# A change to a kernel

A Trainium2 kernel in raw Bass. Each change is traced through the code before it is run; then its result is given, and at the end why.

## The inputs

From the reference program:

~~~python
kernel_name = 'mk_flamingo_gated_d4_seqx_r4_5fc337'
~~~

The reference program's inputs, by name, type and shape:

~~~text
x: float32 [4, 512, 512]
ctx_512: float32 [4, 512, 128]
g_xattn: float32 [4]
g_ffn: float32 [4]
L0_xattn_W_k: float32 [128, 128]
L0_xattn_b_k: float32 [128]
L0_xattn_ln_gamma: float32 [512]
L0_xattn_ln_beta: float32 [512]
L0_ffn_W_syn: float32 [2048, 512]
L0_ffn_b_syn: float32 [2048]
L0_ffn_W_out: float32 [512, 2048]
L0_ffn_b_out: float32 [512]
L0_ffn_gamma: float32 [512]
L0_ffn_beta: float32 [512]
L1_xattn_Wq: float32 [128, 128]
L1_xattn_Wk: float32 [128, 128]
L1_xattn_gamma_raw: float32 []
L1_ffn_weight: float32 [512, 512]
L1_ffn_scale_weight: float32 [512]
L1_ffn_bias: float32 [512]
L2_xattn_Wq: float32 [2048, 512]
L2_xattn_w_kc_q: float32 [16, 128, 384]
L2_xattn_w_kc_kv: float32 [16, 128, 128]
L2_xattn_W_qr: float32 [16, 384, 64]
L2_xattn_W_kr: float32 [16, 128, 64]
L2_xattn_Wo: float32 [512, 2048]
L2_ffn_select_weight: float32 [8, 512, 8]
L2_ffn_select_mean_diff: float32 [8, 512]
L2_ffn_imp_center: float32 [8]
L2_ffn_imp_slope: float32 [8]
L2_ffn_lora_update: float32 [8, 512, 8]
L2_ffn_lora_degen: float32 [8, 512, 8]
L2_ffn_bias_w: float32 [8, 512]
L2_ffn_debias_w: float32 [8, 512]
L3_xattn_Wq: float32 [512, 512]
L3_xattn_Wkv_expand: float32 [1024, 128]
L3_xattn_Wout: float32 [512, 512]
L3_ffn_gate_w: float32 [2, 512]
L3_ffn_w_gate: float32 [2, 2048, 512]
L3_ffn_w_up: float32 [2, 2048, 512]
L3_ffn_w_down: float32 [2, 512, 2048]
~~~

## The kernel

This version passes the check below. Parts that the changes do not touch are left out, as marked.

~~~python
import math
from contextlib import ExitStack
import numpy as np
import concourse.bass as bass
from concourse import mybir
F32 = mybir.dt.float32
F32R = mybir.dt.float32r
I32 = mybir.dt.int32
ALU = mybir.AluOpType
ACT = mybir.ActivationFunctionType
AX = mybir.AxisListType
P = 128
B, S, D, DC = 4, 512, 512, 128
TILES = B * S // P
TB = S // P
C = D // P
HID = 2048
# ... lines 18 to 20 left out
LN_EPS = 1e-5
class InOrder:
    def __init__(self, eng, sem):
        self.eng, self.sem, self.base, self.n = eng, sem, 0, 0
    def __call__(self, instruction):
        self.n += 1
        instruction.then_inc(self.sem, 1)
        self.eng.wait_ge(self.sem, self.base + self.n)
    def later(self, instruction):
        self.n += 1
        instruction.then_inc(self.sem, 1)
    def enter(self, i, per):
        outer = (self.base, self.n)
        self.base, self.n = self.base + self.n + i * per, 0
        return outer
    def leave(self, outer, turns, per):
        assert self.n == per, f"{self.sem}: {self.n} steps a turn, not {per}"
        self.base, self.n = outer[0], outer[1] + turns * per
def program(nc, inp, out, stages=8):
    ctx = ExitStack()
    with ctx:
        sems = {}
        def sem(name):
            if name not in sems:
                sems[name] = ctx.enter_context(nc.semaphore(name))
            return sems[name]
        def sb(name, shape, dt=F32, where=ctx):
            return where.enter_context(nc.sbuf_tensor(name, shape, dt))
        ps = ctx.enter_context(nc.psum_tensor("ps", [P, 8, BANK], F32))
        X_rows = sb("X_rows", [P, TILES, ROW])
        X = X_rows[:, :, 0:D]
# ... lines 52 to 54 left out
        minus_half = sb("minus_half", [P, TB])
# ... lines 56 to 66 left out
        def plain(eng):
            eng.sem_inc(sem("plain"), 1)
        def end_stage(eng, n):
            eng.drain().then_inc(sem("stage_done"), 1)
            eng.wait_ge(sem("stage_done"), 4 * (n + 1))
        def ln_turn(s, i):
            return B * "abcdefgh".index(s) + i
        def norm_vector(dve, k, s, i):
# ... lines 75 to 77 left out
            for j in range(TB):
                (k.later if j < TB - 1 else k)(dve.bn_aggr(ln_mv[:, j, :], ln_stats[:, j, :]))
            dve.tensor_scalar(ln_var[:, :], ln_mv[:, :, 1], LN_EPS, None, ALU.add).then_inc(sem("ln_var"), 1)
            dve.wait_ge(sem("ln_rstd"), ln_turn(s, i) + 1)
            for j in range(TB):
                dve.tensor_scalar(xn[:, j, :], X[:, i * TB + j, :], ln_mv[:, j, 0:1], ln_rstd[:, j:j + 1],
                                  ALU.subtract, ALU.mult).then_inc(sem("ln_xn"), 1)
            dve.wait_ge(sem("ln_xn"), TB * (ln_turn(s, i) + 1))
            for j in range(TB):
                dve.wait_ge(sem("ln_xT_hi"), TB * ln_turn(s, i) + j + 1)
                q = slice(j * P, (j + 1) * P)
# ... lines 89 to 91 left out
        def norm_pool(pool, s, i):
            pool.wait_ge(sem("ln_var"), ln_turn(s, i) + 1)
            pool.tensor_tensor(ln_rstd[:, :], ln_var[:, :], minus_half[:, :], ALU.pow).then_inc(sem("ln_rstd"), 1)
# ... lines 95 to 101 left out
        def norm_scalar(act, s, i):
            for j in range(TB):
# ... lines 104 to 160 stand in the diff
            return lambda name, shape, dt=F32: sb(name, shape, dt, stack[stage])
        m = mem("A")
# ... lines 163 to 166 left out
        a_bk = m("a_bk", [P, 1])
        a_gamma, a_beta = m("a_gamma", [P, S]), m("a_beta", [P, S])
        a_kvT = m("a_kvT", [P, S])
        a_kvT_hi, a_kvT_lo = m("a_kvT_hi", [P, S], F32R), m("a_kvT_lo", [P, S], F32R)
        a_kv_hi, a_kv_lo = m("a_kv_hi", [P, TB, DC], F32R), m("a_kv_lo", [P, TB, DC], F32R)
        a_oT_hi, a_oT_lo = m("a_oT_hi", [P, S], F32R), m("a_oT_lo", [P, S], F32R)
        a_sim = m("a_sim", [P, 2, S])
        a_st = m("a_st", [P, 2, 16])
        m("a_pad", [P, C * HID + 2 * HID - A_WORDS])
        b_raw_syn, b_raw_out = m("b_raw_syn", [P, C * HID]), m("b_raw_out", [P, C * HID])
# ... lines 177 to 183 stand in the diff
        b_y = m("b_y", [P, D])
        b_hT_hi, b_hT_lo = m("b_hT_hi", [P, HC, P], F32R), m("b_hT_lo", [P, HC, P], F32R)
        b_rows = m("b_rows", [P, 3, D])
        b_st = m("b_st", [P, 16])
        b_tk = m("b_tk", [P, 8, TB])
        stack["B"].close()
# ... lines 190 to 196 stand in the diff
        c_w = m("c_w", [P, 2, DC])
        c_w_hi, c_w_lo = m("c_w_hi", [P, 2, DC], F32R), m("c_w_lo", [P, 2, DC], F32R)
        c_qk_hi, c_qk_lo = m("c_qk_hi", [P, 2, S], F32R), m("c_qk_lo", [P, 2, S], F32R)
        c_sim = m("c_sim", [P, TB, S])
# ... lines 201 to 207 stand in the diff
        d_w = m("d_w", [P, C, D])
        d_w_hi, d_w_lo = m("d_w_hi", [P, C, D], F32R), m("d_w_lo", [P, C, D], F32R)
        d_rows = m("d_rows", [P, 2, D])
# ... lines 211 to 292 left out
        def _(sp):
            for name in ("e_blob_used", "e_blob_used", "e_ctx_used", "e_g_used0", "e_g_used1", "g_ctx_used", "e_mg", "e_pair_kept0", "e_pair_kept1"):
                sp.sem_inc(sem(name), 1)
            sp.sem_inc(sem("qk_ps"), QK_AHEAD)
# ... lines 297 to 308 left out
                    sp.dma_start(dst, src).then_inc(sem("b_in"), 16)
            if stages > 1:
                sp.wait_ge(sem("stage_done"), 4)
                for dst, src in ((b_bsyn[:, :], inp["b_syn"]), (b_rows[:, 0, :], inp["b_out"]),
                                 (b_rows[:, 1, :], inp["ffn_gamma"]), (b_rows[:, 2, :], inp["ffn_beta"])):
                    sp.dma_start(dst, src.partition_broadcast(P)).then_inc(sem("b_rows_in"), 16)
            if stages > 2:
                sp.wait_ge(sem("stage_done"), 8)
# ... lines 317 to 320 left out
                sp.wait_ge(sem("stage_done"), 12)
# ... lines 322 to 325 left out
                sp.wait_ge(sem("stage_done"), 16)
# ... lines 327 to 358 left out
                sp.wait_ge(sem("stage_done"), 20)
# ... lines 360 to 365 left out
                sp.wait_ge(sem("stage_done"), 24)
# ... lines 367 to 373 left out
            if stages > 7:
                sp.wait_ge(sem("stage_done"), 28)
# ... lines 376 to 392 left out
                sp.wait_ge(sem("h_scattered"), 16 * TILES)
# ... lines 394 to 400 left out
            sp.wait_ge(sem("x_out"), 16 * TILES)
        @block.gpsimd
        def _(pool):
# ... lines 404 to 406 left out
            k(pool.memset(minus_half[:, :], -0.5))
            pool.affine_select(out=ident[:, :], in_=ident[:, :], compare_op=ALU.not_equal, fill=1.0, base=0,
                               pattern=[[-1, P]], channel_multiplier=1).then_inc(sem("consts"), 1)
# ... lines 410 to 427 stand in the diff
                    if name == "g":
                        k(pool.memset(g_mask[:, :], 0.0))
                        pool.affine_select(out=g_mask[:, :], in_=g_mask[:, :], compare_op=ALU.is_ge, fill=NEG, base=0,
                                           pattern=[[-1, P]], channel_multiplier=1).then_inc(sem("g_mask"), 1)
# ... lines 432 to 440 stand in the diff
                pool.affine_select(out=h_before[:, :], in_=h_before[:, :], compare_op=ALU.is_gt, fill=0.0, base=0,
                                   pattern=[[1, P]], channel_multiplier=-1).then_inc(sem("h_pool"), 1)
                pool.wait_ge(sem("h_route"), 1)
                pool.tensor_tensor(h_r[:, 1, :], h_r[:, 0, :], minus_half[:, 0:1].broadcast_to([P, TILES]), ALU.pow).then_inc(sem("h_pool"), 1)
                pool.wait_ge(sem("h_route"), 4)
                for n in range(TILES):
# ... lines 447 to 449 left out
                for s in range(H_SLOTS):
                    pool.wait_ge(sem("ln_var"), ln_turn("h", s) + 1)
                    pool.tensor_tensor(ln_rstd[:, :], ln_var[:, :], minus_half[:, :], ALU.pow).then_inc(sem("ln_rstd"), 1)
# ... lines 453 to 464 left out
        def _(act):
# ... lines 466 to 468 left out
            act.activation(a_ctx_hi[:, :], a_ctxT[:, :], ACT.Copy).then_inc(sem("weights_hi"), 1)
# ... lines 470 to 484 stand in the diff
                                   accum_out=a_st[:, j % 2, 10:11]).then_inc(sem("a_exp"), 1)
            end_stage(act, 0)
# ... lines 487 to 493 stand in the diff
                            act.wait_ge(sem("b_y_ps"), n - 1)
                        for q in range(4):
                            act.wait_ge(sem("b_hT_ps"), n * 4 + q + 1)
                            act.activation(b_hT[j % 2][0][:, 4 * q:4 * q + 4, :], ps[:, q, :].rearrange("p (c t) -> p c t", c=4),
                                           ACT.Copy).then_inc(sem("b_hT_hi"), 1)
                end_stage(act, 1)
            if stages > 2:
                act.wait_ge(sem("stage_in"), 48)
                act.activation(c_ctx_hi[:, :], c_ctxT[:, :], ACT.Copy).then_inc(sem("weights_hi"), 1)
                act.activation(c_w_hi[:, :, :], c_w[:, :, :], ACT.Copy).then_inc(sem("weights_hi"), 1)
                act.activation(c_g[:, 1:2], c_g[:, 0:1], ACT.Exp, scale=-1.0).then_inc(sem("c_g"), 1)
                with act.Fori(0, B) as i:
                    norm_scalar(act, "c", i)
                    for w in range(2):
                        act.wait_ge(sem("c_qk_ps"), i * 2 + w + 1)
                        act.activation(c_qk_hi[:, w, :], ps[:, 2 + w, :], ACT.Copy).then_inc(sem("c_qk_hi"), 1)
                    for j in range(TB):
                        act.wait_ge(sem("c_sim_ps"), i * TB + j + 1)
                        act.activation(c_sim[:, j, :], ps[:, 4 + j % 2, :], ACT.Copy, scale=SIM1_SCALE).then_inc(sem("c_sim"), 1)
# ... lines 513 to 519 stand in the diff
                act.activation(d_w_hi[:, :, :], d_w[:, :, :], ACT.Copy).then_inc(sem("weights_hi"), 1)
                with act.Fori(0, B) as i:
                    norm_scalar(act, "d", i)
                end_stage(act, 3)
            if stages > 4:
                def e_qk_scalar(turn, d):
                    u = d % 2
                    for w in range(2):
                        act.wait_ge(sem("qk_ps"), QK_AHEAD + turn * E_BODY + d * 2 + w + 1)
                        act.activation(e_qk_hi[:, u, w, :], ps[:, 2 + w, :], ACT.Copy).then_inc(sem("qk_hi"), 1)
                def e_exp_scalar(h, a, t):
                    act.wait_ge(sem("score_max"), h * TB + t + 1)
                    act.activation(e_p[:, a, t, :], ps[:, t % 2, :], ACT.Exp, bias=e_st[:, a, t:t + 1],
                                   accum_out=e_st[:, a, 4 + t:5 + t]).then_inc(sem("exp"), 1)
                def e_head_scalar(turn, hh, tail=False):
                    h = turn * E_BODY + hh
                    for what, t in E_STEPS:
                        if what == "scores" and not (tail and hh == E_BODY - 1):
                            e_exp_scalar(h + 1, (hh + 1) % 2, t)
                        if what == "turned":
                            act.wait_ge(sem("pT_ps"), h * TB + t + 1)
                            act.activation(e_pT_hi[:, t, :], ps[:, 2 + t % 2, :], ACT.Copy).then_inc(sem("pT_hi"), 1)
# ... lines 542 to 544 left out
                    act.activation(e_cT_hi[:, hh % 2, :], ps[:, 1, :], ACT.Copy).then_inc(sem("head_hi"), 1)
                with act.Fori(0, E_HEADS // 4) as i:
                    for v in range(2):
                        for u in range(2):
                            n = (2 * i + v) * 2 + u
                            act.wait_ge(sem("e_u_ps"), n + 1)
                            act.activation(e_u[:, u, :], ps[:, 0, 0:E_R], ACT.Copy).then_inc(sem("e_u"), 1)
# ... lines 552 to 554 left out
                            act.activation(e_qkw[:, v, 0, 0:4 * P].rearrange("p (c n) -> p c n", c=C)[:, :, u * E_R:(u + 1) * E_R],
                                           ps[:, 1, 0:C * E_R].rearrange("p (c n) -> p c n", c=C), ACT.Copy).then_inc(sem("e_mg_hi"), 1)
                            act.activation(e_g[:, v, 0, u * D:(u + 1) * D], ps[:, 2, :], ACT.Copy).then_inc(sem("e_mg_hi"), 1)
                        act.wait_ge(sem(f"e_blob_in{v}"), 32 * (i + 1))
                        act.activation(e_qkw[:, v, 0, 4 * P:5 * P], e_wkr[:, v, :], ACT.Copy).then_inc(sem("e_wkr_hi"), 1)
                with act.Fori(0, B) as i:
                    norm_scalar(act, "e", i)
                    act.wait_ge(sem("e_kvr"), i + 1)
                    act.activation(e_kvr_hi[:, :, :], e_kvr[:, :, :], ACT.Copy).then_inc(sem("e_kvr_hi"), 1)
                    act.wait_ge(sem("e_kT_ps"), i + 1)
                    act.activation(e_kT_hi[:, :], ps[:, 2, :], ACT.Copy).then_inc(sem("e_kT_hi"), 1)
# ... lines 566 to 576 left out
            if stages > 5:
                act.wait_ge(sem("stage_in"), 192)
                act.activation(f_w_hi[:, :, :], f_w[:, :, :], ACT.Copy).then_inc(sem("weights_hi"), 1)
                act.activation(f_d_hi[:, :], f_d[:, :], ACT.Copy).then_inc(sem("weights_hi"), 1)
                with act.Fori(0, B) as i:
                    norm_scalar(act, "f", i)
                    act.wait_ge(sem("ln_xn"), TB * (ln_turn("f", i) + 1))
                    for j in range(TB):
                        act.activation(f_junk[:, :], xn[:, j, :], ACT.Square, accum_out=f_xx[:, j:j + 1]).then_inc(sem("f_xx"), 1)
# ... lines 586 to 589 left out
                    act.activation(f_mT_hi[:, :], ps[0:F_K, 4, :], ACT.Copy).then_inc(sem("f_mT_hi"), 1)
                end_stage(act, 5)
            if stages > 6:
                for n, dst in enumerate((g_wq_hi, g_wo_hi)):
                    act.wait_ge(sem("g_in"), 16 * (n + 1))
                    act.activation(dst[:, :, :], g_w[:, :, :], ACT.Copy).then_inc(sem("weights_hi"), 1)
                act.wait_ge(sem("g_in"), 48)
                act.activation(g_wkv_hi[:, :], g_w[:, 0:2, :].rearrange("p a n -> p (a n)"), ACT.Copy).then_inc(sem("weights_hi"), 1)
                act.wait_ge(sem("g_mask"), 1)
                act.activation(g_mask_r[:, :], g_mask[:, :], ACT.Copy).then_inc(sem("weights_hi"), 1)
                act.activation(g_ident_r[:, :], ident[:, :], ACT.Copy).then_inc(sem("weights_hi"), 1)
                def g_qk_scalar(n, g):
                    act.wait_ge(sem("scores_ps"), TB * (G_HEADS_BEFORE + n * 4))
                    act.activation(g_qk_hi[:, 0, :], g_qT[:, g, :], ACT.Copy).then_inc(sem("qk_hi"), 1)
                    act.activation(g_qk_hi[:, 1, :], g_kT[:, g, :], ACT.Copy).then_inc(sem("qk_hi"), 1)
# ... lines 605 to 607 left out
                def g_exp_scalar(h, hh):
                    for t in range(TB):
                        act.wait_ge(sem("score_max"), h * TB + t + 1)
                        act.activation(g_p[:, t, 0:(t + 1) * P], ps[:, t, 0:(t + 1) * P], ACT.Exp, bias=g_st[:, hh % 2, t:t + 1],
                                       accum_out=g_st[:, hh % 2, 4 + t:5 + t]).then_inc(sem("exp"), 1)
                def g_heads_scalar(n, g, tail):
                    for hh in range(4):
# ... lines 615 to 617 left out
                        for c in range(TB):
                            act.wait_ge(sem("pT_ps"), h * TB + c + 1)
                            act.activation(g_pT_hi[:, c, c * P:], ps[:, 4 + c % 3, c * P:], ACT.Copy).then_inc(sem("pT_hi"), 1)
# ... lines 621 to 624 left out
                        act.activation(xT_hi[r, g, :], ps[r, 7, :], ACT.Copy).then_inc(sem("g_oT_hi"), 1)
                        if hh == 3 and not tail:
                            g_v_scalar(n + 1)
                with act.Fori(0, B) as i:
                    norm_scalar(act, "g", i)
                    act.wait_ge(sem("g_ctx_in"), 16 * (i + 1))
                    act.activation(g_ctx_hi[:, :], g_ctxT[:, :], ACT.Copy).then_inc(sem("g_ctx_hi"), 1)
                    for m_ in range(C):
                        act.wait_ge(sem("g_q_ps"), i * C + m_ + 1)
                        act.activation(g_qT[:, m_, :], ps[:, 2 + m_ % 2, :], ACT.Copy, scale=G_SCALE).then_inc(sem("g_q"), 1)
                        act.wait_ge(sem("g_k_ps"), i * C + m_ + 1)
                        act.activation(g_kT[:, m_, :], ps[:, 4 + m_ % 2, :], ACT.Copy).then_inc(sem("g_k"), 1)
# ... lines 637 to 644 left out
            if stages > 7:
                def h_gu_scalar(n):
# ... lines 647 to 650 left out
                    act.activation(h_w_hi[:, u, 0:2 * D], h_w[:, u, 0:2 * D], ACT.Copy).then_inc(sem("h_gu_hi"), 1)
                def h_d_scalar(n):
# ... lines 653 to 656 left out
                    act.activation(h_w_hi[:, u, 2 * D:], h_w[:, u, 2 * D:], ACT.Copy).then_inc(sem("h_d_hi"), 1)
                def h_hidden_scalar(n):
# ... lines 659 to 662 left out
                    act.activation(h_h_hi[:, u, :], h_h[:, u, :], ACT.Copy).then_inc(sem("h_h_hi"), 1)
# ... lines 664 to 685 left out
        def _(dve):
# ... lines 687 to 693 left out
            with dve.Fori(0, B) as i:
                per = 2 * TB + TB * 9
                o = k.enter(i, per)
# ... lines 697 to 719 stand in the diff
                    k(dve.tensor_tensor(sim, sim, a_gamma[:, :], ALU.mult))
                    k(dve.tensor_tensor(sim, sim, a_beta[:, :], ALU.add))
                    k(dve.tensor_reduce(st[:, 6:7], sim, AX.X, ALU.max))
                    dve.tensor_scalar(st[:, 9:10], st[:, 6:7], -1.0, None, ALU.mult).then_inc(sem("a_max"), 1)
                def a_add_vector(j):
                    n, st = i * TB + j, a_st[:, j % 2, :]
                    dve.wait_ge(sem("a_exp"), n + 1)
                    k(dve.reciprocal(st[:, 14:15], st[:, 10:11]))
                    k(dve.tensor_tensor(st[:, 15:16], st[:, 14:15], tg[:, 0:1], ALU.mult))
                    k(dve.scalar_tensor_tensor(X[:, n, :], a_sim[:, j % 2, :], st[:, 15:16], X[:, n, :], ALU.mult, ALU.add))
# ... lines 730 to 737 left out
                k.leave(o, B, per)
            end_stage(dve, 0)
            if stages > 1:
                for w in range(2):
                    dve.wait_ge(sem("b_in"), 32)
                    dve.tensor_reduce(b_st[:, w:w + 1], b_raw[w], AX.X, ALU.add, apply_absolute_value=True).then_inc(sem("b_abs"), 1)
                for w, (dst, raw) in enumerate(zip(b_weights, b_raw)):
                    dve.wait_ge(sem("b_abs_ps"), w + 1)
                    k(dve.tensor_scalar(b_st[:, 2 + w:3 + w], ps[:, 2 + w, 0:1], 1.0 / (HID * D), None, ALU.mult))
                    k(dve.tensor_scalar(b_st[:, 4:5], b_st[:, 2 + w:3 + w], 1e-8, 0.5, ALU.add, ALU.mult))
                    k(dve.tensor_scalar(b_st[:, 5:6], b_st[:, 4:5], -1.0, None, ALU.mult))
                    for h in range(2):
                        half = slice(h * 2 * HID, (h + 1) * 2 * HID)
                        k(dve.tensor_scalar(b_tmp, raw[:, half], b_st[:, 5:6], None, ALU.is_lt))
                        k(dve.scalar_tensor_tensor(dst[:, half], raw[:, half], b_st[:, 4:5], b_tmp, ALU.is_gt, ALU.subtract))
                dve.wait_ge(sem("b_rows_in"), 64)
# ... lines 754 to 760 stand in the diff
                        for q in range(4):
                            n = (i * TB + j) * 4 + q
# ... lines 763 to 777 stand in the diff
                    def b_hT_vector(j):
                        n = i * TB + j
# ... lines 780 to 785 left out
                    for j in range(TB):
# ... lines 787 to 790 left out
                        dve.scalar_tensor_tensor(b_y[:, :], ps[:, 4 + j % 2, :], b_st[:, 3:4], xn[:, j, :], ALU.mult, ALU.add)\
                            .then_inc(sem("b_y_used"), 1)
                        dve.wait_ge(sem("b_y_used"), n + 1)
                        k(dve.tensor_tensor(b_y[:, :], b_y[:, :], b_rows[:, 0, :], ALU.add))
# ... lines 795 to 802 stand in the diff
                        k(dve.tensor_tensor(X[:, n, :], X[:, n, :], b_y[:, :], ALU.add))
                    k.leave(o, B, per)
                end_stage(dve, 1)
            if stages > 2:
# ... lines 807 to 813 left out
                k(dve.tensor_scalar(c_g[:, 2:3], c_g[:, 1:2], -1.0, 1.0, ALU.mult, ALU.add))
                k(dve.tensor_tensor(c_g[:, 2:3], c_g[:, 2:3], tg[:, 1:2], ALU.mult))
# ... lines 816 to 838 stand in the diff
                    dve.sem_inc(sem("c_A"), 1)
                    for j in range(TB):
                        n = i * TB + j
                        k(dve.scalar_tensor_tensor(X[:, n, :], xn[:, j, :], c_g[:, 2:3], X[:, n, :], ALU.mult, ALU.add))
# ... lines 843 to 845 left out
                        k(dve.scalar_tensor_tensor(X[:, n, :], c_t[:, :], c_g[:, 3:4], X[:, n, :], ALU.mult, ALU.add))
                    k.leave(o, B, per)
                end_stage(dve, 2)
            if stages > 3:
# ... lines 850 to 855 left out
                with dve.Fori(0, B) as i:
                    per = 2 * TB + TB
                    o = k.enter(i, per)
                    norm_vector(dve, k, "d", i)
                    for j in range(TB):
                        n = i * TB + j
                        k(dve.tensor_tensor(X[:, n, :], X[:, n, :], d_rows[:, 1, :], ALU.add))
# ... lines 863 to 868 left out
            if stages > 4:
# ... lines 870 to 877 left out
                def e_max_vector(h, a, t):
                    dve.wait_ge(sem("scores_ps"), h * TB + t + 1)
                    dve.tensor_reduce(e_st[:, a, t:t + 1], ps[:, t % 2, :], AX.X, ALU.max, negate=True).then_inc(sem("score_max"), 1)
# ... lines 881 to 902 left out
                with dve.Fori(0, E_HEADS // 4) as i:
                    for v in range(2):
# ... lines 905 to 917 left out
                        dve.sem_inc(sem("e_blob_used"), 1)
                with dve.Fori(0, B) as i:
                    per = 2 * TB + 4 + E_HEADS
# ... lines 921 to 957 left out
            if stages > 5:
# ... lines 959 to 964 left out
                with dve.Fori(0, B) as i:
                    per = 2 * TB + 36
# ... lines 967 to 1017 left out
            if stages > 6:
# ... lines 1019 to 1058 left out
                with dve.Fori(0, B) as i:
                    per = 2 * TB + C * 4
# ... lines 1061 to 1083 left out
            if stages > 7:
# ... lines 1085 to 1090 left out
                for n in range(TILES):
                    k(dve.bn_stats(h_stats[:, n, :], X[:, n, :]))
                    k(dve.bn_aggr(h_mv[:, n, :], h_stats[:, n, :]))
                    k.later(dve.scalar_tensor_tensor(h_junk[:, :], X[:, n, :], h_mv[:, n, 0:1], h_gw[:, 0, :], ALU.subtract, ALU.mult,
                                                     accum_out=raw[:, n:n + 1]))
# ... lines 1096 to 1152 left out
                def h_var_vector(s):
                    dve.tensor_scalar(ln_var[:, :], ln_mv[:, :, 1], LN_EPS, None, ALU.add).then_inc(sem("ln_var"), 1)
# ... lines 1155 to 1212 left out
        def _(pe):
            pe.wait_ge(sem("consts"), 1)
            pe.wait_ge(sem("weights"), READY["a"])
# ... lines 1216 to 1231 stand in the diff
                    q = slice(j * P, (j + 1) * P)
                    mm3(pe, ps[:, 5 + j % 2, :], a_oT_hi[:, q], a_oT_lo[:, q], a_kvT_hi[:, :], a_kvT_lo[:, :], True, True)\
                        .then_inc(sem("a_sim_ps"), 1)
            end_stage(pe, 0)
            if stages > 1:
                for w in range(2):
                    pe.wait_ge(sem("b_abs"), w + 1)
                    pe.matmul(ps[:, 2 + w, 0:1], ones[:, :], b_st[:, w:w + 1], start=True, stop=True).then_inc(sem("b_abs_ps"), 1)
                pe.wait_ge(sem("weights"), READY["b"])
                with pe.Fori(0, B) as i:
                    norm_tensor(pe, "b", i)
                    for j in range(TB):
                        for q in range(4):
                            n = (i * TB + j) * 4 + q
                            if j >= 1:
                                pe.wait_ge(sem("b_z_used"), n - 3)
# ... lines 1248 to 1276 left out
            if stages > 2:
                pe.wait_ge(sem("weights"), READY["c"])
                with pe.Fori(0, B) as i:
# ... lines 1280 to 1284 left out
                    for j in range(TB):
                        if j >= 2:
                            pe.wait_ge(sem("c_sim"), i * TB + j - 1)
# ... lines 1288 to 1447 left out
            if stages > 6:
# ... lines 1449 to 1484 left out
                with pe.Fori(0, B) as i:
# ... lines 1486 to 1507 left out
                    for j in range(TB):
                        if j >= 2:
                            pe.wait_ge(sem("y_used"), 2 * TILES + i * TB + j - 1)
# ... lines 1511 to 1514 left out
                    pe.wait_ge(sem("y_used"), 2 * TILES + TB * (i + 1))
                end_stage(pe, 6)
            if stages > 7:
# ... lines 1518 to 1520 left out
                pe.matmul(ps[:, 0, 0:TILES], h_before[:, :], h_r[:, 7, :], start=False, stop=True).then_inc(sem("h_rank_ps"), 1)
# ... lines 1522 to 1568 left out
E_HEADS, E_R, E_CQ = 16, 64, 384
# ... lines 1570 to 1581 left out
G_SCALE = float(1.0 / np.sqrt(np.float32(32)))
H_BLOB = 3 * D
ROW = D + 4
# ... lines 1585 to 1591 stand in the diff
    f = np.ascontiguousarray
    def cut(a):
# ... lines 1594 to 1634 left out
    sw, up = (v[n].transpose(1, 0, 2) for n in ("L2_ffn_select_weight", "L2_ffn_lora_update"))
# ... lines 1636 to 1657 left out
~~~

## The check

Each version is built for the chip and then run in the instruction-level simulator with its race detector on. The run must end, and the outputs must be finite and agree with the reference within bounds. A version can fail by a data race, a semaphore race, a deadlock, NaN or inf, wrong values, a read of memory that it has not written, or a refusal by the build. The simulator fills memory that was never written with NaN and refuses most reads of bytes that still belong to an earlier tile.

## Change 1, to the kernel above

~~~diff
--- before.py
+++ after.py
@@ -104,57 +104,51 @@
                 act.wait_ge(sem("ln_xT_ps"), TB * ln_turn(s, i) + j + 1)
                 act.activation(xT_hi[:, :, j * P:(j + 1) * P], ps[:, j, :].rearrange("p (c t) -> p c t", c=C),
                                ACT.Copy).then_inc(sem("ln_xT_hi"), 1)
-        def search_turn(s, i):
-            return (B * "bc".index(s) + i) * (ROUNDS + 1)
-        def search_round(s, i):
-            return (B * "bc".index(s) + i) * ROUNDS
-        def search_vector(dve, k, i, data, junk, low, step, other, cand, cnt, take, kth):
-            mine, theirs = slice(0, 2), slice(2, 4)
-            for v in (low, step, cand):
-                k.later(dve.tensor_scalar(v[:, theirs], v[:, theirs], -1.0, None, ALU.mult))
-            dve.wait_ge(k.sem, k.base + k.n)
+        def search_tries(n, r):
+            return n * (ROUNDS + 1) + r + 1
+        def search_vector(dve, n, counted, data, junk, cand, cnt, w):
+            with dve.Fori(0, ROUNDS) as r:
+                for g in (0, 1):
+                    dve.wait_ge(sem(f"search_try{g}"), search_tries(n, r))
+                    for j in range(g * w, (g + 1) * w):
+                        dve.tensor_scalar(junk[:, j, :], data[:, j, :], cand[:, j:j + 1], 0.0, ALU.is_ge, ALU.add, accum_out=cnt[:, j:j + 1])\
+                            .then_inc(sem(f"search_cnt{g}"), 1)
+        def search_scalar(act, n, counted, data, junk, cand, cnt, w):
+            with act.Fori(0, ROUNDS) as r:
+                for g in (2, 3):
+                    act.wait_ge(sem(f"search_try{g}"), search_tries(n, r))
+                    for j in range(g * w, (g + 1) * w):
+                        act.activation(junk[:, j, :], data[:, j, :], ACT.Sign, bias=cand[:, j:j + 1], accum_out=cnt[:, j:j + 1])\
+                            .then_inc(sem(f"search_cnt{g}"), 1)
+        def search_pool(pool, k, n, counted, low, even, odd, cand, cnt, take, w, kth, size):
+            pool.wait_ge(sem("search_set"), 2 * n + 1)
+            for g in (2, 3):
+                pool.sem_inc(sem(f"search_try{g}"), 1)
+            pool.wait_ge(sem("search_set"), 2 * n + 2)
+            for g in (0, 1):
+                pool.sem_inc(sem(f"search_try{g}"), 1)
+            with pool.Fori(0, ROUNDS // 2) as r:
+                outer = k.enter(r, 2 * SEARCH_POOL_STEPS)
+                for p, now, then in ((0, even, odd), (1, odd, even)):
+                    for g in (2, 0, 3, 1):
+                        q = slice(g * w, (g + 1) * w)
+                        pool.wait_ge(sem(f"search_cnt{g}"), counted + w * (2 * r + p + 1))
+                        plain(pool)
+                        k(pool.tensor_scalar(take[:, q], cnt[:, q], float(kth if g < 2 else 2 * kth - size), None, ALU.is_ge))
+                        k(pool.tensor_tensor(take[:, q], take[:, q], now[:, q], ALU.mult))
+                        k(pool.tensor_tensor(low[:, q], low[:, q], take[:, q], ALU.add))
+                        pool.tensor_tensor(cand[:, q], low[:, q], then[:, q], ALU.add).then_inc(sem(f"search_try{g}"), 1)
+                    k(pool.tensor_scalar(now, now, 0.25, None, ALU.mult))
+                k.leave(outer, ROUNDS // 2, 2 * SEARCH_POOL_STEPS)
+        def search_start(dve, k, low, even, odd, cand, q):
+            k.later(dve.tensor_scalar(odd[:, q], even[:, q], 0.5, None, ALU.mult))
+            k(dve.tensor_tensor(cand[:, q], low[:, q], even[:, q], ALU.add))
             dve.sem_inc(sem("search_set"), 1)
+        def search_vector_end(dve, k, n, low, w):
+            for g in range(4):
+                dve.wait_ge(sem(f"search_try{g}"), search_tries(n, ROUNDS))
             plain(dve)
-            with dve.Fori(0, ROUNDS // 2) as r:
-                outer = k.enter(r, 2 * SEARCH_STEPS)
-                for now, then in ((step, other), (other, step)):
-                    k.later(dve.tensor_scalar(then[:, mine], now[:, mine], 0.5, None, ALU.mult))
-                    for j in (0, 1):
-                        k(dve.tensor_scalar(junk, data[:, j, :], cand[:, j:j + 1], 0.0, ALU.is_ge, ALU.add, accum_out=cnt[:, j:j + 1]))
-                    k(dve.scalar_tensor_tensor(take[:, mine], cnt[:, mine], float(kth), now[:, mine], ALU.is_ge, ALU.mult))
-                    k(dve.tensor_tensor(low[:, mine], low[:, mine], take[:, mine], ALU.add))
-                    k(dve.tensor_tensor(cand[:, mine], low[:, mine], then[:, mine], ALU.add))
-                k.leave(outer, ROUNDS // 2, 2 * SEARCH_STEPS)
-        def search_vector_end(dve, k, s, i, low):
-            dve.wait_ge(sem("search_try"), search_turn(s, i + 1))
-            k(dve.tensor_scalar(low[:, 2:4], low[:, 2:4], -1.0, None, ALU.mult))
-        def search_pool(pool, k, s, i, low, step, half, cand, cnt, take, kth, n):
-            low, step, half, cand, cnt, take = (v[:, 2:4] for v in (low, step, half, cand, cnt, take))
-            pool.wait_ge(sem("search_set"), B * "bc".index(s) + i + 1)
-            pool.sem_inc(sem("search_try"), 1)
-            k(pool.tensor_scalar(half, step, 0.5, None, ALU.mult))
-            plain(pool)
-            with pool.Fori(0, ROUNDS) as r:
-                outer = k.enter(r, SEARCH_POOL_STEPS)
-                pool.wait_ge(sem("search_count"), 2 * (search_round(s, i) + r + 1))
-                plain(pool)
-                k(pool.tensor_scalar(take, cnt, float(2 * kth - n), None, ALU.is_ge))
-                k(pool.tensor_tensor(take, take, step, ALU.mult))
-                k(pool.tensor_tensor(low, low, take, ALU.add))
-                pool.tensor_tensor(cand, low, half, ALU.add).then_inc(sem("search_try"), 1)
-                k(pool.tensor_scalar(step, step, 0.5, None, ALU.mult))
-                pool.wait_ge(sem("search_try"), search_turn(s, i) + r + 2)
-                plain(pool)
-                k(pool.tensor_scalar(half, step, 0.5, None, ALU.mult))
-                k.leave(outer, ROUNDS, SEARCH_POOL_STEPS)
-        def search_scalar(act, s, i, data, junk, cand, cnt):
-            with act.Fori(0, ROUNDS) as r:
-                act.wait_ge(sem("search_try"), search_turn(s, i) + r + 1)
-                t = search_round(s, i) + r
-                for j in (2, 3):
-                    act.activation(junk, data[:, j, :], ACT.Sign, bias=cand[:, j:j + 1], accum_out=cnt[:, j:j + 1])\
-                        .then_inc(sem("search_count"), 1)
-                    act.wait_ge(sem("search_count"), 2 * t + j - 1)
+            k(dve.tensor_scalar(low[:, 2 * w:4 * w], low[:, 2 * w:4 * w], -1.0, None, ALU.mult))
         stack = {}
         def mem(stage):
             stack[stage] = ExitStack()
@@ -177,7 +171,7 @@
         stack["A"].close()
         m = mem("B")
         b_tsyn = m("b_tsyn", [P, C, HID], F32R)
-        b_junk = m("b_junk", [P, 2, HID], mybir.dt.bfloat16)
+        b_junk = m("b_junk", [P, TB, HID], mybir.dt.bfloat16)
         b_bsyn = m("b_bsyn", [P, HID])
         b_tout = m("b_tout", [P, HC, D], F32R)
         b_z = m("b_z", [P, TB, HID])
@@ -190,7 +184,7 @@
         b_weights = [w[:, :, :].rearrange("p a n -> p (a n)") for w in (b_tsyn, b_tout)]
         b_raw = [w[:, :] for w in (b_raw_syn, b_raw_out)]
         b_hT = [(b_hT_hi, b_hT_lo), tuple(w[:, :, :].rearrange("p c (a t) -> p (c a) t", t=P) for w in (xT_hi, xT_lo))]
-        b_tmp = b_junk[:, :, :].rearrange("p a n -> p (a n)")
+        b_tmp = b_junk[:, 0:2, :].rearrange("p a n -> p (a n)")
         m = mem("C")
         c_ctxT = m("c_ctxT", [P, B * S])
         c_ctx_hi, c_ctx_lo = m("c_ctx_hi", [P, B * S], F32R), m("c_ctx_lo", [P, B * S], F32R)
@@ -201,7 +195,7 @@
         c_a = m("c_a", [P, TB, S])
         c_tk = m("c_tk", [P, 8, TB])
         c_g = m("c_g", [P, 4])
-        c_junk = m("c_junk", [P, 2, S])
+        c_junk = m("c_junk", [P, TB, S])
         c_t = m("c_t", [P, S])
         stack["C"].close()
         m = mem("D")
@@ -410,18 +404,18 @@
             with pool.Fori(0, B) as i:
                 norm_pool(pool, "a", i)
                 for j in range(TB):
-                    pool.wait_ge(sem("a_sim_var"), i * TB + j + 1)
-                    pool.tensor_tensor(a_st[:, j % 2, 8:9], a_st[:, j % 2, 7:8], minus_half[:, 0:1], ALU.pow).then_inc(sem("a_sim_rstd"), 1)
+                    pool.wait_ge(sem("row_var"), i * TB + j + 1)
+                    pool.tensor_tensor(a_st[:, j % 2, 8:9], a_st[:, j % 2, 7:8], minus_half[:, 0:1], ALU.pow).then_inc(sem("row_rstd"), 1)
             end_stage(pool, 0)
             if stages > 1:
                 with pool.Fori(0, B) as i:
-                    o = k.enter(i, 1 + SEARCH_POOL_STEPS * ROUNDS)
+                    o = k.enter(i, SEARCH_POOL_STEPS * ROUNDS)
                     norm_pool(pool, "b", i)
-                    search_pool(pool, k, "b", i, *(b_tk[:, r, :] for r in range(6)), SYN_K, HID)
-                    k.leave(o, B, 1 + SEARCH_POOL_STEPS * ROUNDS)
-                    for j in range(TB):
-                        pool.wait_ge(sem("b_y_var"), i * TB + j + 1)
-                        pool.tensor_tensor(b_st[:, 8:9], b_st[:, 7:8], minus_half[:, 0:1], ALU.pow).then_inc(sem("b_y_rstd"), 1)
+                    search_pool(pool, k, i, ROUNDS * i, *(b_tk[:, r, :] for r in range(6)), 1, SYN_K, HID)
+                    k.leave(o, B, SEARCH_POOL_STEPS * ROUNDS)
+                    for j in range(TB):
+                        pool.wait_ge(sem("row_var"), TILES + i * TB + j + 1)
+                        pool.tensor_tensor(b_st[:, 8:9], b_st[:, 7:8], minus_half[:, 0:1], ALU.pow).then_inc(sem("row_rstd"), 1)
                 end_stage(pool, 1)
             for n, name in enumerate("cdefg", 2):
                 if stages > n:
@@ -432,9 +426,9 @@
                     with pool.Fori(0, B) as i:
                         norm_pool(pool, name, i)
                         if name == "c":
-                            o = k.enter(i, 1 + SEARCH_POOL_STEPS * ROUNDS)
-                            search_pool(pool, k, "c", i, *(c_tk[:, r, :] for r in range(6)), SIM_K, S)
-                            k.leave(o, B, 1 + SEARCH_POOL_STEPS * ROUNDS)
+                            o = k.enter(i, SEARCH_POOL_STEPS * ROUNDS)
+                            search_pool(pool, k, B + i, ROUNDS * (B + i), *(c_tk[:, r, :] for r in range(6)), 1, SIM_K, S)
+                            k.leave(o, B, SEARCH_POOL_STEPS * ROUNDS)
                     end_stage(pool, n)
             if stages > 7:
                 k(pool.memset(h_before[:, :], 1.0))
@@ -470,15 +464,15 @@
             act.activation(a_wk_hi[:, :], a_wk[:, :], ACT.Copy).then_inc(sem("weights_hi"), 1)
             with act.Fori(0, B) as i:
                 norm_scalar(act, "a", i)
-                act.wait_ge(sem("a_kvT_ps"), i + 1)
-                act.activation(a_kvT[:, :], ps[:, 2, :], ACT.Identity, bias=a_bk[:, 0:1]).then_inc(sem("a_kvT_f"), 1)
-                act.wait_ge(sem("a_kvT_f"), i + 1)
-                act.activation(a_kvT_hi[:, :], a_kvT[:, :], ACT.Copy).then_inc(sem("a_kvT_hi"), 1)
-                act.wait_ge(sem("a_kv_ps"), i + 1)
+                act.wait_ge(sem("a_ps"), 3 * i + 1)
+                act.activation(a_kvT[:, :], ps[:, 2, :], ACT.Identity, bias=a_bk[:, 0:1]).then_inc(sem("a_hi"), 1)
+                act.wait_ge(sem("a_hi"), 4 * i + 1)
+                act.activation(a_kvT_hi[:, :], a_kvT[:, :], ACT.Copy).then_inc(sem("a_hi"), 1)
+                act.wait_ge(sem("a_ps"), 3 * i + 2)
                 act.activation(a_kv_hi[:, :, :], ps[:, 3, :].rearrange("p (t d) -> p t d", t=TB), ACT.Copy)\
-                    .then_inc(sem("a_kv_hi"), 1)
-                act.wait_ge(sem("a_oT_ps"), i + 1)
-                act.activation(a_oT_hi[:, :], ps[:, 4, :], ACT.Copy).then_inc(sem("a_oT_hi"), 1)
+                    .then_inc(sem("a_hi"), 1)
+                act.wait_ge(sem("a_ps"), 3 * i + 3)
+                act.activation(a_oT_hi[:, :], ps[:, 4, :], ACT.Copy).then_inc(sem("a_hi"), 1)
                 for j in range(TB):
                     act.wait_ge(sem("a_max"), i * TB + j + 1)
                     act.activation(a_sim[:, j % 2, :], a_sim[:, j % 2, :], ACT.Exp, bias=a_st[:, j % 2, 9:10],
@@ -487,7 +481,7 @@
             if stages > 1:
                 with act.Fori(0, B) as i:
                     norm_scalar(act, "b", i)
-                    search_scalar(act, "b", i, b_z, b_junk[:, 1, :], b_tk[:, 3, :], b_tk[:, 4, :])
+                    search_scalar(act, i, ROUNDS * i, b_z, b_junk, b_tk[:, 3, :], b_tk[:, 4, :], 1)
                     for j in range(TB):
                         n = i * TB + j
                         if j >= 2:
@@ -513,7 +507,7 @@
                     for j in range(TB):
                         act.wait_ge(sem("c_sim"), i * TB + j + 1)
                         act.activation(c_a[:, j, :], c_sim[:, j, :], ACT.Sigmoid).then_inc(sem("c_e"), 1)
-                    search_scalar(act, "c", i, c_sim, c_junk[:, 1, :], c_tk[:, 3, :], c_tk[:, 4, :])
+                    search_scalar(act, B + i, ROUNDS * (B + i), c_sim, c_junk, c_tk[:, 3, :], c_tk[:, 4, :], 1)
                 end_stage(act, 2)
             if stages > 3:
                 act.wait_ge(sem("d_ws"), 4)
@@ -697,23 +691,23 @@
                 dve.wait_ge(sem("x_in"), 16 * (i + 1))
                 plain(dve)
                 norm_vector(dve, k, "a", i)
-                dve.wait_ge(sem("a_kvT_hi"), i + 1)
-                dve.tensor_tensor(a_kvT_lo[:, :], a_kvT[:, :], a_kvT_hi[:, :].bitcast(F32), ALU.subtract).then_inc(sem("a_kvT"), 1)
-                dve.wait_ge(sem("a_kv_hi"), i + 1)
+                dve.wait_ge(sem("a_hi"), 4 * i + 2)
+                dve.tensor_tensor(a_kvT_lo[:, :], a_kvT[:, :], a_kvT_hi[:, :].bitcast(F32), ALU.subtract).then_inc(sem("a_lo"), 1)
+                dve.wait_ge(sem("a_hi"), 4 * i + 3)
                 dve.tensor_tensor(a_kv_lo[:, :, :], ps[:, 3, :].rearrange("p (t d) -> p t d", t=TB),
-                                  a_kv_hi[:, :, :].bitcast(F32), ALU.subtract).then_inc(sem("a_kv"), 1)
-                dve.wait_ge(sem("a_oT_hi"), i + 1)
-                dve.tensor_tensor(a_oT_lo[:, :], ps[:, 4, :], a_oT_hi[:, :].bitcast(F32), ALU.subtract).then_inc(sem("a_oT"), 1)
+                                  a_kv_hi[:, :, :].bitcast(F32), ALU.subtract).then_inc(sem("a_lo"), 1)
+                dve.wait_ge(sem("a_hi"), 4 * i + 4)
+                dve.tensor_tensor(a_oT_lo[:, :], ps[:, 4, :], a_oT_hi[:, :].bitcast(F32), ALU.subtract).then_inc(sem("a_lo"), 1)
                 def a_stats_vector(j):
                     st = a_st[:, j % 2, :]
                     dve.wait_ge(sem("a_sim_ps"), i * TB + j + 1)
                     k(dve.bn_stats(st[:, 0:6], ps[:, 5 + j % 2, :]))
                     plain(dve)
                     k(dve.bn_aggr(st[:, 11:13], st[:, 0:6]))
-                    dve.tensor_scalar(st[:, 7:8], st[:, 12:13], float(D) ** -1, 1e-6, ALU.mult, ALU.add).then_inc(sem("a_sim_var"), 1)
+                    dve.tensor_scalar(st[:, 7:8], st[:, 12:13], float(D) ** -1, 1e-6, ALU.mult, ALU.add).then_inc(sem("row_var"), 1)
                 def a_norm_vector(j):
                     n, st, sim = i * TB + j, a_st[:, j % 2, :], a_sim[:, j % 2, :]
-                    dve.wait_ge(sem("a_sim_rstd"), n + 1)
+                    dve.wait_ge(sem("row_rstd"), n + 1)
                     k(dve.tensor_scalar(st[:, 13:14], st[:, 8:9], float(D) ** -0.5, None, ALU.mult))
                     dve.tensor_scalar(sim, ps[:, 5 + j % 2, :], st[:, 11:12], st[:, 13:14], ALU.subtract, ALU.mult).then_inc(sem("a_sim_used"), 1)
                     dve.wait_ge(sem("a_sim_used"), n + 1)
@@ -754,7 +748,7 @@
                 k(dve.tensor_scalar(b_rows[:, 1:3, :], b_rows[:, 1:3, :], tg[:, 4:5], None, ALU.mult))
                 dve.sem_inc(sem("weights"), 1)
                 with dve.Fori(0, B) as i:
-                    per = 2 * TB + TB + 3 + 3 + ROUNDS * SEARCH_STEPS + 1 + TB + TB * 7
+                    per = 2 * TB + TB + 2 * 4 + 1 + TB + TB * 7
                     o = k.enter(i, per)
                     norm_vector(dve, k, "b", i)
                     for j in range(TB):
@@ -763,15 +757,18 @@
                             dve.wait_ge(sem("b_z_ps"), n + 1)
                             dve.scalar_tensor_tensor(b_z[:, j, q * BANK:(q + 1) * BANK], ps[:, 4 + q, :], b_st[:, 2:3],
                                                      b_bsyn[:, q * BANK:(q + 1) * BANK], ALU.mult, ALU.add).then_inc(sem("b_z_used"), 1)
-                    low, step, other, cand, cnt, take = (b_tk[:, r, :] for r in range(6))
-                    dve.wait_ge(sem("b_z_used"), 16 * (i + 1))
-                    for j in range(TB):
-                        k(dve.tensor_reduce(step[:, j:j + 1], b_z[:, j, :], AX.X, ALU.max))
-                    k(dve.tensor_scalar(step, step, 0.0, 0.5, ALU.max, ALU.mult))
-                    k(dve.memset(low, 0.0))
-                    k(dve.tensor_copy(cand, step))
-                    search_vector(dve, k, i, b_z, b_junk[:, 0, :], low, step, other, cand, cnt, take, SYN_K)
-                    search_vector_end(dve, k, "b", i, low)
+                    low, even, odd, cand, cnt, take = (b_tk[:, r, :] for r in range(6))
+                    for half, sign in ((1, -0.5), (0, 0.5)):
+                        q = slice(2 * half, 2 * half + 2)
+                        if half:
+                            dve.wait_ge(sem("b_z_used"), 16 * (i + 1))
+                        for j in range(2 * half, 2 * half + 2):
+                            k(dve.tensor_reduce(even[:, j:j + 1], b_z[:, j, :], AX.X, ALU.max))
+                        k.later(dve.memset(low[:, q], 0.0))
+                        k(dve.tensor_scalar(even[:, q], even[:, q], 0.0, sign, ALU.max, ALU.mult))
+                        search_start(dve, k, low, even, odd, cand, q)
+                    search_vector(dve, i, ROUNDS * i, b_z, b_junk, cand, cnt, 1)
+                    search_vector_end(dve, k, i, low, 1)
                     for j in range(TB):
                         k(dve.scalar_tensor_tensor(b_z[:, j, :], b_z[:, j, :], low[:, j:j + 1], b_z[:, j, :], ALU.is_ge, ALU.mult))
                         dve.sem_inc(sem("b_h"), 1)
@@ -795,8 +792,8 @@
                         k(dve.bn_stats(b_st[:, 9:15], b_y[:, :]))
                         plain(dve)
                         k(dve.bn_aggr(b_st[:, 4:6], b_st[:, 9:15]))
-                        dve.tensor_scalar(b_st[:, 7:8], b_st[:, 5:6], LN_EPS, None, ALU.add).then_inc(sem("b_y_var"), 1)
-                        dve.wait_ge(sem("b_y_rstd"), n + 1)
+                        dve.tensor_scalar(b_st[:, 7:8], b_st[:, 5:6], LN_EPS, None, ALU.add).then_inc(sem("row_var"), 1)
+                        dve.wait_ge(sem("row_rstd"), TILES + n + 1)
                         k(dve.tensor_scalar(b_y[:, :], b_y[:, :], b_st[:, 4:5], b_st[:, 8:9], ALU.subtract, ALU.mult))
                         k(dve.tensor_tensor(b_y[:, :], b_y[:, :], b_rows[:, 1, :], ALU.mult))
                         k(dve.tensor_tensor(b_y[:, :], b_y[:, :], b_rows[:, 2, :], ALU.add))
@@ -816,23 +813,27 @@
                 k(dve.tensor_scalar(c_g[:, 3:4], c_g[:, 1:2], 0.5, None, ALU.mult))
                 k(dve.tensor_tensor(c_g[:, 3:4], c_g[:, 3:4], tg[:, 1:2], ALU.mult))
                 with dve.Fori(0, B) as i:
-                    per = 2 * TB + 2 * TB + 3 + 3 + ROUNDS * SEARCH_STEPS + 1 + TB + 2 * TB
+                    per = 2 * TB + 2 * TB + 2 * 5 + 1 + TB + 2 * TB
                     o = k.enter(i, per)
                     norm_vector(dve, k, "c", i)
                     for w in range(2):
                         dve.wait_ge(sem("c_qk_hi"), i * 2 + w + 1)
                         dve.tensor_tensor(c_qk_lo[:, w, :], ps[:, 2 + w, :], c_qk_hi[:, w, :].bitcast(F32), ALU.subtract)\
                             .then_inc(sem("c_qk"), 1)
-                    low, step, other, cand, cnt, take = (c_tk[:, r, :] for r in range(6))
-                    dve.wait_ge(sem("c_sim"), TB * (i + 1))
-                    for j in range(TB):
-                        k(dve.tensor_reduce(step[:, j:j + 1], c_sim[:, j, :], AX.X, ALU.max))
-                        k(dve.tensor_reduce(low[:, j:j + 1], c_sim[:, j, :], AX.X, ALU.min))
-                    k(dve.tensor_tensor(step, step, low, ALU.subtract))
-                    k(dve.tensor_scalar(step, step, 0.5, None, ALU.mult))
-                    k(dve.tensor_tensor(cand, low, step, ALU.add))
-                    search_vector(dve, k, i, c_sim, c_junk[:, 0, :], low, step, other, cand, cnt, take, SIM_K)
-                    search_vector_end(dve, k, "c", i, low)
+                    low, even, odd, cand, cnt, take = (c_tk[:, r, :] for r in range(6))
+                    for half, sign in ((1, -1.0), (0, 1.0)):
+                        q = slice(2 * half, 2 * half + 2)
+                        if half:
+                            dve.wait_ge(sem("c_sim"), TB * (i + 1))
+                        for j in range(2 * half, 2 * half + 2):
+                            k(dve.tensor_reduce(even[:, j:j + 1], c_sim[:, j, :], AX.X, ALU.max))
+                            k(dve.tensor_reduce(low[:, j:j + 1], c_sim[:, j, :], AX.X, ALU.min))
+                        k(dve.tensor_tensor(even[:, q], even[:, q], low[:, q], ALU.subtract))
+                        k.later(dve.tensor_scalar(low[:, q], low[:, q], sign, None, ALU.mult))
+                        k(dve.tensor_scalar(even[:, q], even[:, q], 0.5 * sign, None, ALU.mult))
+                        search_start(dve, k, low, even, odd, cand, q)
+                    search_vector(dve, B + i, ROUNDS * (B + i), c_sim, c_junk, cand, cnt, 1)
+                    search_vector_end(dve, k, B + i, low, 1)
                     dve.wait_ge(sem("c_e"), TB * (i + 1))
                     for j in range(TB):
                         k(dve.scalar_tensor_tensor(c_a[:, j, :], c_sim[:, j, :], low[:, j:j + 1], c_a[:, j, :], ALU.is_ge, ALU.mult))
@@ -1216,16 +1217,16 @@
             with pe.Fori(0, B) as i:
                 norm_tensor(pe, "a", i)
                 mm3(pe, ps[:, 2, :], a_wk_hi[:, :], a_wk_lo[:, :], a_ctx_hi[:, bass.ts(i, S)], a_ctx_lo[:, bass.ts(i, S)],
-                    True, True).then_inc(sem("a_kvT_ps"), 1)
-                pe.wait_ge(sem("a_kvT"), i + 1)
+                    True, True).then_inc(sem("a_ps"), 1)
+                pe.wait_ge(sem("a_lo"), 3 * i + 1)
                 for j in range(TB):
                     t = pe.transpose(ps[:, 3, j * P:(j + 1) * P], a_kvT[:, j * P:(j + 1) * P], ident[:, :])
-                t.then_inc(sem("a_kv_ps"), 1)
-                pe.wait_ge(sem("a_kv"), i + 1)
+                t.then_inc(sem("a_ps"), 1)
+                pe.wait_ge(sem("a_lo"), 3 * i + 2)
                 for j in range(TB):
                     t = mm3(pe, ps[:, 4, :], a_kv_hi[:, j, :], a_kv_lo[:, j, :], xT_hi[:, j, :], xT_lo[:, j, :], j == 0, j == TB - 1)
-                t.then_inc(sem("a_oT_ps"), 1)
-                pe.wait_ge(sem("a_oT"), i + 1)
+                t.then_inc(sem("a_ps"), 1)
+                pe.wait_ge(sem("a_lo"), 3 * i + 3)
                 for j in range(TB):
                     if j >= 2:
                         pe.wait_ge(sem("a_sim_used"), i * TB + j - 1)
@@ -1585,7 +1586,7 @@
 H_SLOTS, H_TURN = B + 1, 7
 SYN_K = max(1, int(HID * (1.0 - 0.9)))
 ROUNDS = 26
-SEARCH_STEPS, SEARCH_POOL_STEPS = 6, 5
+SEARCH_POOL_STEPS = 13
 SIM_K = max(1, int(S * 0.3))
 SIM1_SCALE = 1.0 / (math.sqrt(32.0) * 4)
 def layout(v):
~~~

### Trace

1. The diff, in order.
   - Search helpers: rewritten into four column groups with semaphores `search_try0..3`, `search_cnt0..3` and `search_set`. The step buffers become `even`/`odd`.
   - `b_junk` goes from `[P, 2, HID]` to `[P, TB, HID]` bf16, and `b_tmp` becomes `b_junk[:, 0:2, :]`.
   - `c_junk` goes from `[P, 2, S]` to `[P, TB, S]`.
   - Pool stages a, b, c: `row_var`/`row_rstd` replace two pairs of names, and there are new step counts.
   - ACT, DVE and PE in stage a: `a_ps`, `a_hi` and `a_lo` are merged counters.
   - DVE in b and c: new set-up by halves and new `per`.
   - `SEARCH_POOL_STEPS` becomes 13.

2. Does the halving stay right? Call the first step s, so `even`=s and `odd`=s/2. Trip 0, p=0 takes s and builds `cand` with s/2, then `even` becomes s/4. With p=1 it takes s/2 and builds with s/4, then `odd` becomes s/8. Trip 6 starts at s/4096 and trip 12 at s/4^12. The sequence is the same as plain halving.

3. Signs. Columns 2:4 in b get `low`=0 and `even`=-0.5·max. In c they get `low`=-min and `even`=-0.5·(max-min). ACT computes Sign(data + cand) with `cand` negated, and the threshold `2 * kth - size` matches the sign sum. `search_vector_end` negates columns 2:4 back. The values agree.

4. Pool counts. Each p has 4 groups × 3 `k` steps + 1 = 13, so a trip has 26, and `leave` expects `2 * 13`. Thirteen trips give 338 = 13·26 = `SEARCH_POOL_STEPS * ROUNDS`. The assertion holds.

5. DVE counts. In b each half has memset, scale, odd and cand, 4 beside the reduces, which makes `2 * TB + TB + 2 * 4 + 1 + ...`. In c each half has 5 beside the `2 * TB` reduces. Junk passes no longer count in `k`. Both `per` values match.

6. Search waits. For n=0, r=0 the wait is `search_try` ≥ 1, met by `pool.sem_inc`. Pool then waits `search_cnt` ≥ 1 and the cand op makes `search_try` 2. For r=25 the wait is 26, and the end needs 27. For n=1, r=0 it needs 28. For n=4 (first of c), `counted`=104 and the first wait is 105. The `search_set` waits are 1 and 2, then 9 and 10 at n=4. Nothing waits in a circle.

7. Can rewriting `junk`, `cnt` or `cand` race with the previous round? ACT's write of `junk[:, 2, :]` increments `search_cnt2`, Pool waits for it, and Pool's cand op increments `search_try2`, which ACT waits for. The same chain holds for the other groups, each on its own column.

8. Pool's last `k(pool.tensor_scalar(now, now, 0.25, ...))` follows the last `search_try1`, so DVE can leave the search before `odd` is written. Is the next image's write to `odd` ordered? Pool's `k` waits for that write before Pool serves `row_rstd` in b or the next `ln_rstd` in c, and DVE waits for those before set-up. It is ordered.

9. Merged counters. ACT's `a_hi` goes 1, 2, 3, 4 for i=0, and increment 3 needs `a_ps` ≥ 2, hence `a_lo` ≥ 1, hence DVE past `a_hi` ≥ 2. For i=3 the DVE waits are 14, 15 and 16. `a_ps` and `a_lo` move in the same lock step. `row_var` reaches 16 in a, and b starts at `TILES + 1` = 17 on both sides. No wait is met early.

10. Where do the larger buffers land? Stage A's tensors end with `m("a_pad", [P, C * HID + 2 * HID - A_WORDS])`, followed by `b_raw_syn` and `b_raw_out`. By its form the pad brings the A part to 4·2048 + 2·2048 = 12288 words. The printed A tensors come to 5665 words, leaving room for the four left-out declarations. `b_raw_syn` then covers about words 12288 to 20480 and `b_raw_out` about 20480 to 28672 from the stage base. `stack["A"].close()` frees them and B starts again at that base.

11. B before the change: `b_tsyn` 8192 words, `b_junk` 2·2048·2 bytes = 2048 words, `b_bsyn` 2048 words. That sums to 12288, so `b_bsyn` at 10240 to 12288 lay below the raw weights. `b_tout` lay on `b_raw_syn` and `b_z` on `b_raw_out`.

12. B after: `b_junk` is 4·2048·2 bytes = 16384 bytes = 4096 words, at 8192 to 12288. `b_bsyn` moves to 12288 to 14336, about the first 2048 words of `b_raw_syn`. The pad line is unchanged, and no hunk touches `A_WORDS`. `b_tout` moves to 14336 to 22528.

13. Who writes `b_bsyn`, and when? SP does `sp.wait_ge(sem("stage_done"), 4)` and then starts the DMA whose first pair is `(b_bsyn[:, :], inp["b_syn"])`. DVE, past the same barrier, runs `dve.tensor_reduce(b_st[:, w:w + 1], b_raw[w], ...)` and then both ternary passes over `raw[:, half]`. For w=0, h=0 they read raw words 0 to 4096, which overlap the DMA's 2048. SP waits for nothing from DVE between the barrier and that DMA. DVE waits for `b_rows_in` ≥ 64 only after all the raw reads.

14. Could some order still exist? `stage_done` 4 says only that stage A ended, and the raw reads come after it. The `b_abs` and `b_abs_ps` exchange is between DVE and PE. The Trainium skill's DMA page gives the completion semaphore as the ordering available, and DVE's wait on it stands after the reads. The DMA write and the DVE reads of the same bytes are unordered.

15. The moved `b_tout`: its first half writes 14336 to 18432 while `b_raw_out` begins at about 20480. Its second half reaches 22528, over raw words already consumed. That part closes. Its first half stays clear of `b_bsyn`.

16. `c_junk` grows by 4 KiB in stage C with no printed pinned overlay. Total space cannot be formed from the printed lines. `b_tmp` still holds 4096 bf16 elements, which fits one half.

17. Weighing: the search, counters and signs close. The growth of `b_junk` pushes `b_bsyn` onto live `b_raw_syn` bytes, and the overlap is there on every schedule. The race detector should report it at the start of stage B; damaged weights would be the later symptom. The forecast is a data race.

Verdict before the run: it fails with a data race (chance of passing: 6 in 100).

### Result

The version failed with a data race.

~~~text
RaceCondition: Single-core race (core 0)
WRITE(b_bsyn) without proper synchronization with prior op WRITE(b_raw_syn) that updates b_in to 16, but this WRITE only waited on b_in >= 0. Both are SDMA packets (numbered per (queue, engine) ring, over the whole run, in the order their producers registered them): prior is packets on HWDGE queue of SP (qSPDynamicHW) engines 0,1,2,3,4,5,6,7,8,9,10,11,12,13,14,15 (#11 on engine 0); current is packets on HWDGE queue of SP (qSPDynamicHW) engines 0,1,2,3,4,5,6,7,8,9,10,11,12,13,14,15 (#13 on engine 0): same ring (engine 0), but no packet from #11 up to (not including) #13 carries DMB or WB, and a [cut]
Prior Instruction I-76 :  SP DMACopy out=[dt.float32@b_raw_syn_set:[[8192, 128], [1, 8192]]] in=[dt.float32@in_wsynT_set:[[8192, 128], [1, 8192]]] queue=qSPDynamicHW mode=Copy oob_is_err=True cce_op=AluOpType.bypass single_packet=False ant_dge_precooked=True  update:S[b_in]+=16
Current Instruction I-79 :  SP DMACopy wait:S[stage_done]>=4 out=[dt.float32@b_bsyn_set:[[2048, 128], [1, 2048]]] in=[dt.float32@in_b_syn_set:[[0, 128], [1, 2048]]] queue=qSPDynamicHW mode=Copy oob_is_err=True cce_op=AluOpType.bypass single_packet=False ant_dge_precooked=True  update:S[b_rows_in]+=16
~~~

## Trying a fix

Steps 12 and 13 found the overlap. Prior I-76, DMA #11 on engine 0, fills `b_raw_syn`; current I-79, #13, writes `b_bsyn` waiting only on `stage_done` >= 4, with `b_in` >= 0. The ring note is cut. Placing `b_bsyn` before `b_junk` restores clear space.

~~~diff
--- before.py
+++ after.py
@@ -172,6 +172,6 @@
         m = mem("B")
         b_tsyn = m("b_tsyn", [P, C, HID], F32R)
+        b_bsyn = m("b_bsyn", [P, HID])
         b_junk = m("b_junk", [P, TB, HID], mybir.dt.bfloat16)
-        b_bsyn = m("b_bsyn", [P, HID])
         b_tout = m("b_tout", [P, HC, D], F32R)
         b_z = m("b_z", [P, TB, HID])
~~~

`b_bsyn` takes words 8192 to 10240 and `b_junk` 10240 to 14336. `b_tmp` uses only the words up to 12288; the rest of `b_junk` is first written by the search, after the raw weights are consumed. `b_tout` and everything behind it stay put, and the space total is unchanged. The remaining risk is a hidden fault in the search or in a left-out overlay with `c_junk`. Chance of passing: 85 in 100.

The patched version passed the check.

The pass confirms that `b_bsyn` at words 8192 to 10240 is clear of the raw weights. The patched version was not run on a chip. The patch cures the fault: the addresses change, while the four rows of `b_junk` and every overlap in time stay. The order of the two declarations gives up nothing. `c_junk` grew as well, but the pass shows no second place to mend. That the words at issue start at 12288 still rests on the left-out `A_WORDS`.

## Why change 1 failed

The rule is in the Trainium skill's DMA page: two DMAs through one engine are not ordered in their writes, and the first one's completion semaphore is what orders a dependent second. The stage barrier does not stand in for it, since no printed stage A line waits for the raw loads. Before the change the addresses alone protected these lines, because `b_bsyn` lay below `b_raw_syn`. A chip would be harmed too: the bias rows can overwrite weights before DVE has read them (not run).

The trace in hindsight. The real cause was reached. Steps 11 to 13 decided it, and they hold: the sum of the sizes puts `b_bsyn` on raw weights, and SP waits only for `stage_done`. The pair named in step 14, "The DMA write and the DVE reads", is a real hazard, but the message names an earlier one that the trace passed over, the load I-76. Steps 10 to 12 rested on the left-out `A_WORDS` and on the form of the pad; the message confirms the overlap. The patched version keeps the new search and merged counters, which supports steps 2 to 9 for the simulator.

To carry over. When a buffer grows in a stage whose memory overlays an earlier stage's live or prefetched buffers, add up the addresses of every tensor declared after it, and check which wait orders the first write of each moved one against both the loads and the reads of the bytes it now covers.
